# Label-conditioned layers, windowed attention and a top-two mixture of experts

A Trainium2 kernel in Tile, and a series of changes to it. Each change is traced through the code, then its result is given.

The kernel sorts 128 sequences by type label and works through them as 35 tiles of 128 rows, in nine groups of up to four tiles. Each group is a Python generator; `weave` starts one every 16 rounds and advances every live generator by one `yield` per round, older groups first, so several groups overlap in the code order. Pool gathers rows and per-label weights and scatters results to the DRAM tiles `x2o` and `xs`, SP loads the `wiwo` weights, and PE, ACT and DVE do the matmuls, activations and normalisations. A second phase runs 71 blocks of `xs` through the chosen expert and scatters them to `ybuf`, and a last loop adds the three parts. Semaphores follow from the tile accesses, `after` adds waits for scattered rows, and the `bufs` of each tag bound how far groups run ahead.

## The inputs

The reference program's inputs, by name, type and shape:

~~~text
x: float32 [128, 32, 128]
itok_B_0_8: int32 [128]
itok_B_0_2: int32 [128]
L0_cond_W1: float32 [10, 128, 32]
L0_cond_b1: float32 [10, 32]
L0_cond_W2: float32 [10, 32, 128]
L0_cond_b2: float32 [10, 128]
L0_cond_gamma: float32 [10, 128]
L0_cond_beta: float32 [10, 128]
L0_ffn_w_gate: float32 [512, 128]
L0_ffn_w_up: float32 [512, 128]
L0_ffn_w_down: float32 [128, 512]
L1_cond_wi: float32 [5, 128, 512]
L1_cond_wo: float32 [5, 512, 128]
L1_cond_swi: float32 [2, 128, 512]
L1_cond_swo: float32 [2, 512, 128]
L1_cond_g1: float32 [384, 128]
L1_cond_g2: float32 [128, 3]
L1_ffn_ln1_g: float32 [128]
L1_ffn_ln1_b: float32 [128]
L1_ffn_w_qkv: float32 [128, 384]
L1_ffn_b_qkv: float32 [384]
L1_ffn_w_o: float32 [128, 128]
L1_ffn_b_o: float32 [128]
L1_ffn_ln2_g: float32 [128]
L1_ffn_ln2_b: float32 [128]
L1_ffn_gate_w: float32 [128, 8]
L1_ffn_gate_b: float32 [8]
L1_ffn_W1: float32 [8, 128, 512]
L1_ffn_b1: float32 [8, 512]
L1_ffn_W2: float32 [8, 512, 128]
L1_ffn_b2: float32 [8, 128]
~~~

## The kernel

This version passes the check below.

~~~python
from contextlib import ExitStack, nullcontext
import concourse.bass as bass
import concourse.tile as tile
from concourse import mybir
from concourse._compat import with_exitstack
F32 = mybir.dt.float32
BF16 = mybir.dt.bfloat16
I32 = mybir.dt.int32
U32 = mybir.dt.uint32
F32R = mybir.dt.float32r
AF = mybir.ActivationFunctionType
ALU = mybir.AluOpType
AX = mybir.AxisListType
P = 128
D = 128
F = 512
NB = 128
NTOK = 4096
NT = 35
GS = 4
NE = 8
CAPR = 4096 + 640
NBLK = 71
EVERY = 16
LABELS = None
XR = 130
BIGI = 1000000
MAGIC = 12582912.0
EPS = 1e-5
C_ID = 0
C_TRI = 128
C_M32 = 256
C_BLK = 384
C_MB = 512
C_MH = 516
C_PM = 520
C_PD = 521
C_PI = 522
C_M16 = 524
C_I8 = 528
C_I35 = 536
C_T4 = 571
C_LANG = 608
C_I140 = 704
C_BO = 844
C_NM = 972
C_EB = 1100
C_I71 = 1108
C_N = 1180
def _const():
    import numpy as np
    c = np.zeros((P, C_N), np.float32)
    p = np.arange(P)
    c[:, C_ID : C_ID + P] = np.eye(P)
    c[:, C_TRI : C_TRI + P] = p[:, None] < p[None, :]
    c[:, C_M32 : C_M32 + P] = p[None, :] // 32
    c[:16, C_BLK : C_BLK + P] = (np.arange(16) % 4)[:, None] == (p // 32)[None, :]
    c[:, C_MB : C_MB + 4] = (p // 32)[:, None] == np.arange(4)[None, :]
    c[:, C_MH : C_MH + 4] = ((p // 8) % 4)[:, None] == np.arange(4)[None, :]
    c[:, C_PM] = p % 32
    c[:, C_PD] = p // 32
    c[:, C_PI] = p
    c[:16, C_M16 : C_M16 + 4] = (np.arange(16) // 4)[:, None] == np.arange(4)[None, :]
    c[:, C_I8 : C_I8 + 8] = np.arange(8)
    c[:, C_I35 : C_I35 + 35] = np.arange(35)
    c[:, C_T4 : C_T4 + 35] = 4 * np.arange(35)
    c[:, C_LANG : C_LANG + 96] = -1.0
    for s in (0, 32, 64):
        c[:, C_LANG + s : C_LANG + s + 10] = np.arange(10)
    c[:, C_I140 : C_I140 + 140] = np.arange(140)
    for s in (10, 42, 74):
        c[s, C_BO : C_BO + P] = 1.0
    c[:4, C_NM : C_NM + P] = np.where((p // 32)[None, :] == np.arange(4)[:, None], 0.0, -1e30)
    c[:, C_EB : C_EB + 8] = np.arange(8) * CAPR
    c[:, C_I71 : C_I71 + 71] = np.arange(71)
    return c
@with_exitstack
def kernel_body(
    ctx: ExitStack,
    tc: tile.TileContext,
    x: bass.AP,
    lang: bass.AP,
    typ: bass.AP,
    l0tab: bass.AP,
    biasr: bass.AP,
    wffn: bass.AP,
    wiwo: bass.AP,
    sw: bass.AP,
    g1p: bass.AP,
    wqkv: bass.AP,
    wo4: bass.AP,
    moew: bass.AP,
    misc: bass.AP,
    cst: bass.AP,
    out: bass.AP,
    dbg=None,
):
    nc = tc.nc
    pe, dve, act, pool, sp = nc.tensor, nc.vector, nc.scalar, nc.gpsimd, nc.sync
    ISQ = 1.0 / (8.0 ** 0.5)
    cp = ctx.enter_context(tc.tile_pool(name="cp", bufs=1))
    sm = ctx.enter_context(tc.tile_pool(name="sm", bufs=2))
    ph1 = ctx.enter_context(ExitStack())
    p1 = ph1.enter_context(tc.tile_pool(name="p1", bufs=1))
    p2 = ph1.enter_context(tc.tile_pool(name="p2", bufs=2))
    ps = ph1.enter_context(tc.tile_pool(name="ps", bufs=1, space=bass.MemoryType.PSUM))
    dp = ctx.enter_context(tc.tile_pool(name="dp", bufs=1, space=bass.MemoryType.DRAM))
    xs = dp.tile([NE * CAPR + P, XR], F32, name="xs")
    x2o = dp.tile([NTOK, D], F32, name="x2o")
    ybuf = dp.tile([2 * NTOK, D], F32, name="ybuf")
    uid = [0]
    PB = {"b": 3, "c": 2, "d": 2, "o": 1}
    def PS(tag="b", dt=F32):
        uid[0] += 1
        return ps.tile([P, 512 if dt == F32 else 1024], dt, tag=tag, name=f"ps{uid[0]}", bufs=PB[tag])
    def sb(pl, shape, dt=F32, tag=None, **kw):
        uid[0] += 1
        return pl.tile(shape, dt, tag=tag, name=f"{tag}_{uid[0]}", **kw)
    def mm(o, l, r, s=True, e=True):
        return pe.matmul(o, l, r, start=s, stop=e)
    def after(ins, prev):
        for q in prev:
            tc.add_manual_dep(
                ins.ins,
                q.ins.name,
                mybir.DependencyInfo(mybir.DependencyClass.Sync, mybir.DependencyReason.DATA),
                reason="scattered rows",
            )
    def disjoint(ins, prev):
        for q in prev:
            tc.declare_no_dep(ins.ins, q.ins, reason="disjoint rows")
    def behind(lst, k):
        return tc.issue_after(lst[-k].ins) if len(lst) >= k else nullcontext()
    wld = []
    c = cp.tile([P, C_N], F32, name="cst_sb")
    lab = cp.tile([P, 2], I32, name="lab")
    sp.dma_start(lab[:, 0:1], lang)
    sp.dma_start(lab[:, 1:2], typ)
    sp.dma_start(c, cst)
    wf = p1.tile([P, 3 * F], F32, name="wf", tag="pr")
    sp.dma_start(wf, wffn)
    bt = p1.tile([96, 384], F32, name="bt", tag="bt")
    pool.memset(bt, 0.0)
    for s in (0, 32, 64):
        sp.dma_start(bt[s : s + 11, :], biasr)
    mi = cp.tile([P, 26], F32, name="mi")
    sp.dma_start(mi, misc)
    wsi = p1.tile([P, 2 * F], F32, name="wsi", tag="hs")
    sp.dma_start(wsi, sw[:, 0 : 2 * F])
    wso = cp.tile([P, 2 * F], F32, name="wso")
    sp.dma_start(wso, sw[:, 2 * F : 4 * F])
    swh = cp.tile([P, 2 * F], F32R, name="swh")
    swl = cp.tile([P, 2 * F], F32R, name="swl")
    wg1 = cp.tile([P, 3 * D], F32, name="wg1")
    sp.dma_start(wg1, g1p)
    wq = cp.tile([P, 3 * D], F32, name="wq")
    sp.dma_start(wq, wqkv)
    wo = cp.tile([P, 4 * D], F32, name="wo")
    sp.dma_start(wo, wo4)
    BQ, BK, BV, G1, B1, G2, B2 = range(7)
    GW, GB, W2G = 7, 15, 23
    ident = c[:, C_ID : C_ID + P]
    identb = cp.tile([P, P], BF16, name="identb")
    dve.tensor_copy(identb, ident)
    trib = cp.tile([P, P], BF16, name="trib")
    dve.tensor_copy(trib, c[:, C_TRI : C_TRI + P])
    ones = cp.tile([P, P], F32, name="ones")
    pool.memset(ones, 1.0)
    onesb = cp.tile([P, P], BF16, name="onesb")
    pool.memset(onesb, 1.0)
    bob = cp.tile([96, P], BF16, name="bob")
    dve.tensor_copy(bob, c[0:96, C_BO : C_BO + P])
    nmb = cp.tile([4, P], BF16, name="nmb")
    dve.tensor_copy(nmb, c[0:4, C_NM : C_NM + P])
    blkb = cp.tile([4, P], BF16, name="blkb")
    dve.tensor_copy(blkb, c[0:4, C_BLK : C_BLK + P])
    mhalf = cp.tile([P, GS], F32, name="mhalf")
    pool.memset(mhalf, -0.5)
    ebase = cp.tile([P, GS], F32, name="ebase")
    pool.memset(ebase, 2.718281828459045)
    labf = cp.tile([P, 2], F32, name="labf")
    dve.tensor_copy(labf, lab)
    oht = cp.tile([P, 5], F32, name="oht")
    dve.tensor_scalar(oht, c[:, C_I8 : C_I8 + 5], labf[:, 1:2], None, ALU.is_equal)
    psa = PS()
    mm(psa[:, 0:5], c[:, C_TRI : C_TRI + P], oht)
    mm(psa[:, 8:13], ones, oht)
    pc = cp.tile([P, 5], F32, name="pc")
    dve.tensor_scalar(pc, psa[:, 8:13], 0.25, 0.375, ALU.mult, ALU.add)
    dve.tensor_scalar(pc, pc, MAGIC, None, ALU.add)
    dve.tensor_scalar(pc, pc, MAGIC, 4.0, ALU.subtract, ALU.mult)
    st5 = cp.tile([P, 6], F32, name="st5")
    dve.memset(st5[:, 0:1], 0.0)
    for e in range(5):
        dve.tensor_add(st5[:, e + 1 : e + 2], st5[:, e : e + 1], pc[:, e : e + 1])
    rk = cp.tile([P, 5], F32, name="rk")
    dve.tensor_add(rk, psa[:, 0:5], st5[:, 0:5])
    dve.tensor_mul(rk, rk, oht)
    pos = cp.tile([P, 4], F32, name="pos")
    dve.tensor_reduce(pos[:, 0:1], rk, AX.X, ALU.add)
    dve.tensor_scalar(pos[:, 1:2], pos[:, 0:1], 0.25, -0.375, ALU.mult, ALU.add)
    dve.tensor_scalar(pos[:, 1:2], pos[:, 1:2], MAGIC, None, ALU.add)
    dve.tensor_scalar(pos[:, 1:2], pos[:, 1:2], MAGIC, None, ALU.subtract)
    dve.scalar_tensor_tensor(pos[:, 2:3], pos[:, 1:2], -4.0, pos[:, 0:1], ALU.mult, ALU.add)
    selq = cp.tile([P, P], F32, name="selq")
    dve.tensor_scalar(selq, c[:, C_M32 : C_M32 + P], pos[:, 2:3], None, ALU.is_equal)
    et = cp.tile([P, 3, NT], F32, name="et")
    dve.tensor_scalar(et[:, 2, :], c[:, C_I35 : C_I35 + NT], pos[:, 1:2], None, ALU.is_equal)
    dve.tensor_scalar(et[:, 0, :], et[:, 2, :], c[:, C_PI : C_PI + 1], None, ALU.mult)
    dve.tensor_scalar(et[:, 1, :], et[:, 2, :], labf[:, 0:1], None, ALU.mult)
    psb = PS()
    mm(psb[:, 0 : 3 * NT], selq, et.rearrange("p a t -> p (a t)"))
    xif = cp.tile([P, NT], F32, name="xif")
    dve.tensor_scalar(xif, psb[:, 0:NT], 32.0, c[:, C_PM : C_PM + 1], ALU.mult, ALU.add)
    xidx = cp.tile([P, NT], I32, name="xidx")
    dve.tensor_copy(xidx, xif)
    widx = cp.tile([P, NT], I32, name="widx")
    dve.tensor_scalar(widx, psb[:, NT : 2 * NT], 32.0, c[:, C_PM : C_PM + 1], ALU.mult, ALU.add)
    valid = cp.tile([P, NT], F32, name="valid")
    dve.tensor_copy(valid, psb[:, 2 * NT : 3 * NT])
    inv = cp.tile([P, NT], F32, name="inv")
    dve.tensor_scalar(inv, valid, -float(BIGI), float(BIGI), ALU.mult, ALU.add)
    oidx = cp.tile([P, NT], I32, name="oidx")
    dve.tensor_add(oidx, xif, inv)
    te = cp.tile([P, NT], F32, name="te")
    dve.tensor_scalar(te, c[:, C_T4 : C_T4 + NT], st5[:, 1:2], None, ALU.is_ge)
    for e in range(2, 5):
        dve.scalar_tensor_tensor(te, c[:, C_T4 : C_T4 + NT], st5[:, e : e + 1], te, ALU.is_ge, ALU.add)
    tei = cp.tile([P, NT], I32, name="tei")
    dve.tensor_copy(tei, te)
    ohl = cp.tile([P, 96], F32, name="ohl")
    dve.tensor_scalar(ohl, c[:, C_LANG : C_LANG + 96], labf[:, 0:1], None, ALU.is_equal)
    pm = cp.tile([P, 4 * NT], F32, name="pm")
    dve.tensor_scalar(pm, c[:, C_I140 : C_I140 + 4 * NT], pos[:, 0:1], None, ALU.is_equal)
    psc = PS()
    mm(psc[0:96, 0 : 4 * NT], ohl, pm)
    ohs = cp.tile([96, 4 * NT], BF16, name="ohs")
    dve.tensor_copy(ohs, psc[0:96, 0 : 4 * NT])
    b3 = cp.tile([96, 384], BF16, name="b3")
    dve.tensor_copy(b3[0:32, :], bt[0:32, :])
    bh = p1.tile([96, 384], BF16, name="bh", tag="bh")
    for s in (32, 64):
        q = slice(s, s + 32)
        dve.tensor_copy(bh[q, :], bt[q, :])
        dve.tensor_sub(bt[q, :], bt[q, :], bh[q, :])
    dve.tensor_copy(b3[32:64, :], bt[32:64, :])
    dve.tensor_copy(bh[64:96, :], bt[64:96, :])
    dve.tensor_sub(b3[64:96, :], bt[64:96, :], bh[64:96, :])
    wt = cp.tile([P, 3 * F], BF16, name="wt")
    wm = cp.tile([P, 16], F32, name="wm")
    dve.tensor_reduce(wm[:, 0:3], wf.rearrange("p (a f) -> p a f", a=3), AX.X, ALU.add, apply_absolute_value=True)
    psd = PS()
    mm(psd[:, 0:3], ones, wm[:, 0:3])
    dve.tensor_scalar(wm[:, 3:6], psd[:, 0:3], 1.0 / (D * F), 1e-5, ALU.mult, ALU.max)
    dve.reciprocal(wm[:, 6:9], wm[:, 3:6])
    dve.tensor_scalar(wm[:, 9:12], wm[:, 3:6], 1.0 / 127.0, None, ALU.mult)
    for i in range(3):
        q = slice(i * F, (i + 1) * F)
        dve.tensor_scalar(wf[:, q], wf[:, q], wm[:, 6 + i : 7 + i], MAGIC, ALU.mult, ALU.add)
    dve.tensor_scalar(wf, wf, MAGIC, 1.0, ALU.subtract, ALU.min)
    dve.tensor_scalar(wt, wf, -1.0, None, ALU.max)
    act.copy(swh, wsi)
    dve.tensor_sub(swl, wsi, swh.bitcast(F32))
    bqm = cp.tile([P, 8], F32, name="bqm")
    dve.tensor_scalar(bqm[:, 0:4], c[:, C_MB : C_MB + 4], mi[:, BQ : BQ + 1], None, ALU.mult)
    dve.tensor_scalar(bqm[:, 4:8], c[:, C_MH : C_MH + 4], mi[:, BK : BK + 1], None, ALU.mult)
    def lnstats(src, n, tag):
        stt = sb(sm, [P, GS, 6], tag=tag + "s")
        mv = sb(sm, [P, GS, 2], tag=tag + "m")
        for j in range(n):
            dve.bn_stats(stt[:, j, :], src[:, j, :])
            dve.bn_aggr(mv[:, j, :], stt[:, j, :])
        r = sb(sm, [P, GS], tag=tag + "r")
        pool.tensor_scalar(r[:, 0:n], mv[:, 0:n, 1], EPS, 1.0, ALU.add, ALU.mult)
        pool.tensor_tensor(r[:, 0:n], r[:, 0:n], mhalf[:, 0:n], ALU.pow)
        return mv, r
    run = cp.tile([P, 1, 8], F32, name="run0")
    dve.tensor_copy(run[:, 0, :], c[:, C_EB : C_EB + 8])
    run = run[:, 0, :]
    xs_sc = []
    x2_sc = []
    fills = []
    zf = cp.tile([P, 4, XR], F32, name="zf")
    pool.memset(zf, 0.0)
    pool.memset(zf[:, :, XR - 1].bitcast(I32), BIGI)
    dmy = sp.dma_start(xs[NE * CAPR : NE * CAPR + P, :], zf[:, 0, :])
    NG = (NT + GS - 1) // GS
    st = {"run": run}
    def group(g):
        t0 = g * GS
        n = min(GS, NT - t0)
        N = n * P
        T = [slice(j * P, (j + 1) * P) for j in range(n)]
        xg = sb(p2, [P, GS, D], tag="xg")
        wg = sb(p2, [P, GS, 257], tag="wg")
        for j in range(n):
            t = t0 + j
            pool.indirect_dma_start(
                out=xg[:, j, :], out_offset=None, in_=x[:, :],
                in_offset=bass.IndirectOffsetOnAxis(ap=xidx[:, t : t + 1], axis=0),
            )
            if g and j % 2:
                yield
        for j in range(n):
            t = t0 + j
            pool.indirect_dma_start(
                out=wg[:, j, :], out_offset=None, in_=l0tab[:, :],
                in_offset=bass.IndirectOffsetOnAxis(ap=widx[:, t : t + 1], axis=0),
            )
            if g and j % 2:
                yield
        ohx = sb(p2, [96, F], BF16, tag="ohx")
        pool.tensor_scalar(
            ohx[:, 0:N].rearrange("p (s k) -> p s k", k=32),
            ohs[:, 4 * t0 : 4 * (t0 + n)].unsqueeze(2).to_broadcast([96, 4 * n, 32]),
            1.0, 0.0, ALU.mult, ALU.add,
        )
        yield
        yield
        pX = PS("b")
        for j in range(n):
            pe.transpose(pX[:, T[j]], xg[:, j, :], ident)
        xT = sb(p1, [P, F], tag="xT")
        act.copy(xT[:, 0:N], pX[:, 0:N])
        pW = PS("b")
        for j in range(n):
            pe.transpose(pW[:, T[j]], wg[:, j, 0:D], ident)
        w1T = sb(p1, [P, F], tag="w1T")
        act.copy(w1T[:, 0:N], pW[:, 0:N])
        yield
        pH = PS("b")
        for j in range(n):
            mm(pH[:, T[j]], w1T[:, T[j]], xT[:, T[j]], True, False)
            mm(pH[:, T[j]], nmb, blkb, False, True)
        hT = sb(p1, [P, F], tag="hT")
        for j in range(n):
            act.activation(hT[:, T[j]], pH[:, T[j]], AF.Relu, bias=wg[:, j, 256:257])
        yield
        pY = PS("b")
        for j in range(n):
            mm(pY[:, T[j]], hT[:, T[j]], wg[:, j, D : 2 * D], True, False)
            mm(pY[:, T[j]], ohx[:, T[j]], b3[:, 0:D], False, True)
        y = sb(p1, [P, GS, D], tag="y")
        dve.tensor_add(y[:, 0:n, :], pY[:, 0:N].rearrange("p (j d) -> p j d", d=D), xg[:, 0:n, :])
        mv, rs = lnstats(y, n, "l0")
        yield
        for jj in range(0, n, 2):
            pG = PS("b")
            for j in range(jj, min(jj + 2, n)):
                mm(pG[:, (j - jj) * 256 : (j - jj) * 256 + 256], ohx[:, T[j]], b3[:, D : 3 * D])
            for j in range(jj, min(jj + 2, n)):
                o = (j - jj) * 256
                dve.scalar_tensor_tensor(y[:, j, :], y[:, j, :], mv[:, j, 0:1], pG[:, o : o + D], ALU.subtract, ALU.mult)
                dve.scalar_tensor_tensor(y[:, j, :], y[:, j, :], rs[:, j : j + 1], pG[:, o + D : o + 256], ALU.mult, ALU.add)
        yield
        s1 = sb(sm, [P, 6, GS], tag="s1")
        dve.tensor_reduce(s1[:, 0, 0:n], y[:, 0:n, :], AX.X, ALU.max, apply_absolute_value=True)
        dve.tensor_scalar(s1[:, 0, 0:n], s1[:, 0, 0:n], 1e-5, None, ALU.max)
        dve.reciprocal(s1[:, 1, 0:n], s1[:, 0, 0:n])
        dve.tensor_scalar(s1[:, 1, 0:n], s1[:, 1, 0:n], 127.0, None, ALU.mult)
        dve.tensor_scalar(s1[:, 2, 0:n], s1[:, 0, 0:n], wm[:, 9:10], None, ALU.mult)
        dve.tensor_scalar(s1[:, 3, 0:n], s1[:, 0, 0:n], wm[:, 10:11], None, ALU.mult)
        for j in range(n):
            dve.tensor_scalar(y[:, j, :], y[:, j, :], s1[:, 1, j : j + 1], MAGIC, ALU.mult, ALU.add)
        yq = sb(p1, [P, GS, D], BF16, tag="yq")
        act.activation(yq[:, 0:n, :], y[:, 0:n, :], AF.Copy, bias=-MAGIC)
        yield
        pQ = PS("b", BF16)
        for j in range(n):
            pe.transpose(pQ[:, T[j]], yq[:, j, :], identb)
        qT = sb(p1, [P, F], BF16, tag="qT")
        dve.tensor_copy(qT[:, 0:N], pQ[:, 0:N])
        yield
        pr = sb(p1, [P, GS, F], tag="pr")
        s2 = sb(sm, [P, 4, GS], tag="s2")
        for j in range(n):
            pg = PS("b")
            mm(pg, qT[:, T[j]], wt[:, 0:F])
            pu = PS("b")
            mm(pu, qT[:, T[j]], wt[:, F : 2 * F])
            gt = sb(p2, [P, F], tag="gt")
            act.activation(gt, pg, AF.Silu, scale=s1[:, 2, j : j + 1])
            dve.tensor_mul(pr[:, j, :], pu, gt)
            dve.tensor_reduce(s2[:, 0, j : j + 1], pr[:, j, :], AX.X, ALU.max, apply_absolute_value=True)
            yield
        dve.tensor_mul(s2[:, 0, 0:n], s2[:, 0, 0:n], s1[:, 3, 0:n])
        dve.tensor_scalar(s2[:, 0, 0:n], s2[:, 0, 0:n], 1e-5, None, ALU.max)
        dve.reciprocal(s2[:, 1, 0:n], s2[:, 0, 0:n])
        dve.scalar_tensor_tensor(s2[:, 1, 0:n], s2[:, 1, 0:n], 127.0, s1[:, 3, 0:n], ALU.mult, ALU.mult)
        dve.tensor_scalar(s2[:, 2, 0:n], s2[:, 0, 0:n], wm[:, 11:12], None, ALU.mult)
        nqs = []
        for j in range(n):
            dve.tensor_scalar(pr[:, j, :], pr[:, j, :], s2[:, 1, j : j + 1], MAGIC, ALU.mult, ALU.add)
            nq = sb(p2, [P, F], BF16, tag="nq", bufs=4)
            pool.tensor_scalar(nq, pr[:, j, :], -MAGIC, 1.0, ALU.add, ALU.mult)
            nqs.append(nq)
        yield
        yield
        wld_ = []
        for j in range(n):
            w = sb(p2, [P, 2 * F], tag="wiwo", bufs=4)
            with behind(wld, 6):
                v = sp.value_load(tei[0:1, t0 + j : t0 + j + 1], min_val=0, max_val=4)
            wld.append(sp.dma_start(w, wiwo[bass.ds(v, 1), :, :].rearrange("a p f -> p (a f)")))
            wld_.append(w)
        x1 = sb(p2, [P, GS, D], tag="x1", bufs=3)
        pD = PS("b")
        nTs = []
        for j in range(n + 1):
            if j < n:
                pN = PS("b", BF16)
                for k in range(4):
                    pe.transpose(pN[:, k * P : (k + 1) * P], nqs[j][:, k * P : (k + 1) * P], identb)
                nT = sb(p2, [P, F], BF16, tag="nT")
                act.copy(nT, pN[:, 0:F])
                nTs.append(nT)
            if j:
                for k in range(4):
                    mm(pD[:, T[j - 1]], nTs[j - 1][:, k * P : (k + 1) * P], wt[:, 2 * F + k * P : 2 * F + (k + 1) * P], k == 0, k == 3)
            yield
        for j in range(n):
            dve.scalar_tensor_tensor(x1[:, j, :], pD[:, T[j]], s2[:, 2, j : j + 1], xg[:, j, :], ALU.mult, ALU.add)
        if dbg:
            sp.dma_start(dbg["x1"][t0 * P : t0 * P + N].rearrange("(j p) d -> p j d", p=P), x1[:, 0:n, :])
        for _ in range(4 - n):
            yield
            yield
        yield
        pT = PS("c")
        for j in range(n):
            pe.transpose(pT[:, T[j]], x1[:, j, :], ident)
        x1T = sb(p1, [P, F], tag="x1T")
        act.copy(x1T[:, 0:N], pT[:, 0:N])
        xh = sb(p1, [P, F], F32R, tag="xh")
        dve.tensor_copy(xh[:, 0:N], x1T[:, 0:N])
        xl = sb(p1, [P, F], F32R, tag="xl")
        dve.tensor_sub(xl[:, 0:N], x1T[:, 0:N], xh[:, 0:N].bitcast(F32))
        yield
        hs = sb(p1, [P, 2, 4, F], tag="hs")
        hes = []
        E = sb(p1, [P, GS, 3 * D], tag="E")
        tk = sb(sm, [16, 3 * D], tag="tk")
        def eo1(j):
            ph = PS("c")
            for k in range(4):
                mm(ph[:, k * P : (k + 1) * P], wld_[j][:, k * P : (k + 1) * P], x1T[:, T[j]])
            he = sb(p2, [P, F], tag="he", bufs=3)
            act.activation(he, ph, AF.Relu)
            hes.append(he)
        for s in range(2):
            for k in range(4):
                ph = PS("c")
                q = slice(s * F + k * P, s * F + (k + 1) * P)
                mm(ph[:, 0:N], swl[:, q], xh[:, 0:N], True, False)
                mm(ph[:, 0:N], swh[:, q], xl[:, 0:N], False, False)
                mm(ph[:, 0:N], swh[:, q], xh[:, 0:N], False, True)
                act.activation(hs[:, s, k, 0:N], ph[:, 0:N], AF.Relu)
                if s and k in (0, 2):
                    eo1(k // 2)
                yield
        for j in range(n):
            pE = PS("c")
            for s in range(2):
                for k in range(4):
                    mm(pE[:, (s + 1) * D : (s + 2) * D], hs[:, s, k, T[j]], wso[:, s * F + k * P : s * F + (k + 1) * P], k == 0, k == 3)
            yield
            for k in range(4):
                mm(pE[:, 0:D], hes[j][:, k * P : (k + 1) * P], wld_[j][:, F + k * P : F + (k + 1) * P], k == 0, k == 3)
            act.copy(E[:, j, :], pE[:, 0 : 3 * D])
            sp.dma_start(tk[4 * j : 4 * j + 4, :], E[0:P:32, j, :])
            if j + 2 < n:
                eo1(j + 2)
            yield
        for _ in range(4 - n):
            yield
            yield
        yield
        yield
        m = 4 * n
        pk = PS("c")
        for i in range(3):
            pe.transpose(pk[:, i * 16 : i * 16 + m], tk[0:m, i * D : (i + 1) * D], ident[0:m, 0:m])
        tkT = sb(sm, [P, 48], tag="tkT")
        for i in range(3):
            dve.tensor_copy(tkT[:, i * 16 : i * 16 + m], pk[:, i * 16 : i * 16 + m])
        yield
        pk = PS("c")
        for i in range(3):
            mm(pk[0:m, 0:D], tkT[:, i * 16 : i * 16 + m], wg1[:, i * D : (i + 1) * D], i == 0, i == 2)
        gh = sb(sm, [16, D], tag="gh")
        dve.tensor_scalar(gh[0:m, :], pk[0:m, 0:D], 0.0, None, ALU.max)
        yield
        pk = PS("c")
        pe.transpose(pk[:, 0:m], gh[0:m, :], ident[0:m, 0:m])
        ghT = sb(sm, [P, 16], tag="ghT")
        dve.tensor_copy(ghT[:, 0:m], pk[:, 0:m])
        yield
        pk = PS("c")
        mm(pk[0:m, 0:3], ghT[:, 0:m], mi[:, W2G : W2G + 3])
        gs = sb(sm, [16, 16], tag="gs")
        dve.tensor_reduce(gs[0:m, 0:1], pk[0:m, 0:3], AX.X, ALU.max, negate=True)
        dve.tensor_scalar(gs[0:m, 1:4], pk[0:m, 0:3], gs[0:m, 0:1], None, ALU.add)
        pool.tensor_tensor(gs[0:m, 1:4], ebase[0:m, 0:3], gs[0:m, 1:4], ALU.pow)
        dve.tensor_reduce(gs[0:m, 4:5], gs[0:m, 1:4], AX.X, ALU.add)
        dve.reciprocal(gs[0:m, 5:6], gs[0:m, 4:5])
        dve.tensor_scalar(gs[0:m, 1:4], gs[0:m, 1:4], gs[0:m, 5:6], None, ALU.mult)
        gm = sb(sm, [16, GS, 3], tag="gm")
        dve.tensor_mul(
            gm[0:m],
            gs[0:m, 1:4].unsqueeze(1).to_broadcast([m, GS, 3]),
            c[0:m, C_M16 : C_M16 + GS].unsqueeze(2).to_broadcast([m, GS, 3]),
        )
        yield
        pk = PS("c")
        mm(pk[:, 0:12], c[0:m, C_BLK : C_BLK + P], gm[0:m].rearrange("p a b -> p (a b)"))
        wk = sb(sm, [P, GS, 3], tag="wk")
        dve.tensor_copy(wk.rearrange("p a b -> p (a b)"), pk[:, 0:12])
        z = sb(p2, [P, GS, D], tag="z")
        for j in range(n):
            dve.tensor_scalar(z[:, j, :], E[:, j, 0:D], wk[:, j, 0:1], None, ALU.mult)
            dve.scalar_tensor_tensor(z[:, j, :], E[:, j, D : 2 * D], wk[:, j, 1:2], z[:, j, :], ALU.mult, ALU.add)
            dve.scalar_tensor_tensor(z[:, j, :], E[:, j, 2 * D : 3 * D], wk[:, j, 2:3], z[:, j, :], ALU.mult, ALU.add)
        if dbg:
            sp.dma_start(dbg["z"][t0 * P : t0 * P + N].rearrange("(j p) d -> p j d", p=P), z[:, 0:n, :])
        mv, rs = lnstats(z, n, "l1")
        zn = sb(p1, [P, GS, D], tag="zn")
        for j in range(n):
            dve.tensor_scalar(zn[:, j, :], z[:, j, :], mv[:, j, 0:1], rs[:, j : j + 1], ALU.subtract, ALU.mult)
        yield
        yield
        yield
        pT = PS("d")
        for j in range(n):
            pe.transpose(pT[:, T[j]], zn[:, j, :], ident)
        zT = sb(p1, [P, F], tag="zT")
        act.activation(zT[:, 0:N], pT[:, 0:N], AF.Identity, bias=mi[:, B1 : B1 + 1], scale=mi[:, G1 : G1 + 1])
        yield
        pq = PS("d")
        mm(pq[:, 0:N], wq[:, 0:D], zT[:, 0:N])
        qm = sb(p1, [P, 4, F], tag="qm")
        for i in range(4):
            act.activation(qm[:, i, 0:N], pq[:, 0:N], AF.Identity, bias=bqm[:, i : i + 1], scale=c[:, C_MB + i : C_MB + i + 1])
        yield
        pk = PS("d")
        mm(pk[:, 0:N], wq[:, D : 2 * D], zT[:, 0:N])
        kb = sb(p1, [P, 4, F], tag="kb")
        for i in range(4):
            dve.tensor_scalar(kb[:, i, 0:N], pk[:, 0:N], c[:, C_MH + i : C_MH + i + 1], bqm[:, 4 + i : 5 + i], ALU.mult, ALU.add)
        yield
        pv = PS("d")
        for j in range(n):
            mm(pv[:, T[j]], zT[:, T[j]], wq[:, 2 * D : 3 * D])
        vm = sb(p1, [P, 4, F], tag="vm")
        yield
        for i in range(4):
            act.activation(vm[:, i, 0:N], pv[:, 0:N], AF.Copy, scale=c[:, C_MB + i : C_MB + i + 1])
        ATs = []
        Us = []
        pO = PS("o")
        for r in range(2 * n + 8):
            if r % 2 == 0 and r // 2 < n:
                j = r // 2
                pS = PS("d")
                for b in range(4):
                    tok = slice(j * P + 32 * b, j * P + 32 * b + 32)
                    for i in range(4):
                        mm(pS[32 * b : 32 * b + 32, i * P : (i + 1) * P], qm[:, i, tok], kb[:, :, tok])
                mx = sb(sm, [P, 3, 16], tag="mx")
                S3 = pS.rearrange("p (h k) -> p h k", k=32)
                dve.tensor_reduce(mx[:, 0, :], S3, AX.X, ALU.max)
                A = sb(p2, [P, F], tag="A")
                A3 = A.rearrange("p (h k) -> p h k", k=32)
                dve.tensor_tensor(A3, S3, mx[:, 0, :].unsqueeze(2).to_broadcast([P, 16, 32]), ALU.subtract)
                act.activation(A, A, AF.Exp, scale=ISQ)
                dve.tensor_reduce(mx[:, 1, :], A3, AX.X, ALU.add)
                dve.reciprocal(mx[:, 2, :], mx[:, 1, :])
                pool.tensor_tensor(A3, A3, mx[:, 2, :].unsqueeze(2).to_broadcast([P, 16, 32]), ALU.mult)
                AT = sb(p2, [P, F], tag="AT", bufs=3)
                dve.transpose(AT, A)
                ATs.append(AT)
            if r % 2 and 0 <= (r - 5) // 2 < n:
                j = (r - 5) // 2
                pU = PS("d")
                for i in range(4):
                    for b in range(4):
                        mm(pU[32 * i : 32 * i + 32, b * P : (b + 1) * P], vm[:, b, j * P + 32 * i : j * P + 32 * i + 32], ATs[j][:, i * P : (i + 1) * P])
                U = sb(p2, [P, 4, 4, 32], tag="U", bufs=3)
                act.activation(U.rearrange("p h b q -> p b h q"), pU.rearrange("p (b h q) -> p b h q", b=4, h=4), AF.Identity, bias=mi[:, BV : BV + 1])
                Us.append(U)
            if r % 2 and 0 <= (r - 7) // 2 < n:
                j = (r - 7) // 2
                for i in range(4):
                    mm(pO[:, T[j]], Us[j][:, i, :, :].rearrange("p b q -> p (b q)"), wo[:, i * D : (i + 1) * D], i == 0, False)
                mm(pO[:, T[j]], bob, b3[:, 0:D], False, True)
            yield
        for _ in range(4 - n):
            yield
            yield
        x2 = sb(p2, [P, GS, D], tag="x2")
        dve.tensor_add(x2[:, 0:n, :], pO[:, 0:N].rearrange("p (j d) -> p j d", d=D), z[:, 0:n, :])
        if dbg:
            sp.dma_start(dbg["x2"][t0 * P : t0 * P + N].rearrange("(j p) d -> p j d", p=P), x2[:, 0:n, :])
        mv, rs = lnstats(x2, n, "l2")
        row = sb(p2, [P, 2, GS, XR], tag="row")
        for j in range(n):
            dve.tensor_scalar(row[:, 0, j, 0:D], x2[:, j, :], mv[:, j, 0:1], rs[:, j : j + 1], ALU.subtract, ALU.mult)
        pool.tensor_scalar(row[:, 1, 0:n, 0:D], row[:, 0, 0:n, 0:D], 1.0, 0.0, ALU.mult, ALU.add)
        xb = sb(p1, [P, GS, D], tag="xb")
        pool.tensor_tensor(xb[:, 0:n, :], x1[:, 0:n, :], x2[:, 0:n, :], ALU.add)
        for j in range(n):
            t = t0 + j
            s = pool.indirect_dma_start(
                out=x2o[:, :], out_offset=bass.IndirectOffsetOnAxis(ap=oidx[:, t : t + 1], axis=0),
                in_=xb[:, j, :], in_offset=None, bounds_check=NTOK - 1, oob_is_err=False,
            )
            disjoint(s, x2_sc)
            x2_sc.append(s)
            if j % 2:
                yield
        yield
        pT = PS("d")
        for j in range(n):
            pe.transpose(pT[:, T[j]], row[:, 0, j, 0:D], ident)
        h2T = sb(p1, [P, F], tag="h2T")
        act.activation(h2T[:, 0:N], pT[:, 0:N], AF.Identity, bias=mi[:, B2 : B2 + 1], scale=mi[:, G2 : G2 + 1])
        yield
        pL = PS("d")
        for j in range(n):
            mm(pL[:, j * 8 : j * 8 + 8], h2T[:, T[j]], mi[:, GW : GW + 8])
        L = sb(sm, [P, GS, 8], tag="L")
        dve.tensor_add(L[:, 0:n, :], pL[:, 0 : 8 * n].rearrange("p (j e) -> p j e", e=8), mi[:, GB : GB + 8].unsqueeze(1).to_broadcast([P, n, 8]))
        mx8 = sb(sm, [P, GS, 8], tag="mx8")
        ix8 = sb(sm, [P, GS, 8], U32, tag="ix8")
        for j in range(n):
            dve.max(mx8[:, j, :], L[:, j, :])
            dve.max_index(ix8[:, j, :], mx8[:, j, :], L[:, j, :])
        ixf = sb(sm, [P, GS, 2], tag="ixf")
        dve.tensor_copy(ixf[:, 0:n, :], ix8[:, 0:n, 0:2])
        O = sb(sm, [P, 2, GS, 8], tag="O")
        for k in range(2):
            dve.tensor_tensor(
                O[:, k, 0:n, :],
                c[:, C_I8 : C_I8 + 8].unsqueeze(1).to_broadcast([P, n, 8]),
                ixf[:, 0:n, k].unsqueeze(2).to_broadcast([P, n, 8]),
                ALU.is_equal,
            )
        Ov = sb(sm, [P, GS, 8], tag="Ov")
        dve.tensor_add(Ov[:, 0:n, :], O[:, 0, 0:n, :], O[:, 1, 0:n, :])
        Ob = sb(sm, [P, GS, 8], BF16, tag="Ob")
        dve.tensor_mul(Ob[:, 0:n, :], Ov[:, 0:n, :], valid[:, t0 : t0 + n].unsqueeze(2).to_broadcast([P, n, 8]))
        e2 = sb(sm, [P, 4, GS], tag="e2")
        dve.tensor_sub(e2[:, 0, 0:n], mx8[:, 0:n, 1], mx8[:, 0:n, 0])
        pool.tensor_tensor(e2[:, 1, 0:n], ebase[:, 0:n], e2[:, 0, 0:n], ALU.pow)
        dve.tensor_scalar(e2[:, 2, 0:n], e2[:, 1, 0:n], 1.0, None, ALU.add)
        dve.reciprocal(e2[:, 3, 0:n], e2[:, 2, 0:n])
        dve.tensor_copy(row[:, 0, 0:n, D], e2[:, 3, 0:n])
        dve.tensor_mul(row[:, 1, 0:n, D], e2[:, 1, 0:n], e2[:, 3, 0:n])
        yield
        pR = PS("d")
        Obf = Ob[:, 0:n, :].rearrange("p j e -> p (j e)")
        mm(pR[:, 0 : 8 * n], trib, Obf)
        mm(pR[:, 32 : 32 + 8 * n], onesb, Obf)
        runs = sb(sm, [P, GS + 1, 8], tag="runs")
        dve.tensor_copy(runs[:, 0, :], st["run"])
        for j in range(n):
            dve.tensor_add(runs[:, j + 1, :], runs[:, j, :], pR[:, 32 + 8 * j : 40 + 8 * j])
        st["run"] = runs[:, n, :]
        RB = sb(sm, [P, GS, 8], tag="RB")
        dve.tensor_add(RB[:, 0:n, :], pR[:, 0 : 8 * n].rearrange("p (j e) -> p j e", e=8), runs[:, 0:n, :])
        ds_ = sb(sm, [P, 2, GS], tag="ds")
        dsi = sb(sm, [P, 2, GS], I32, tag="dsi")
        for k in range(2):
            dve.tensor_mul(O[:, k, 0:n, :], O[:, k, 0:n, :], RB[:, 0:n, :])
            dve.tensor_reduce(ds_[:, k, 0:n], O[:, k, 0:n, :], AX.X, ALU.add)
            dve.tensor_add(dsi[:, k, 0:n], ds_[:, k, 0:n], inv[:, t0 : t0 + n])
            dve.tensor_scalar(row[:, k, 0:n, D + 1].bitcast(I32), xif[:, t0 : t0 + n], float(k * NTOK), None, ALU.add)
        for j in range(n):
            for k in range(2):
                s = pool.indirect_dma_start(
                    out=xs[:, :], out_offset=bass.IndirectOffsetOnAxis(ap=dsi[:, k, j : j + 1], axis=0),
                    in_=row[:, k, j, :], in_offset=None, bounds_check=NE * CAPR - 1, oob_is_err=False,
                )
                disjoint(s, xs_sc + [dmy])
                after(s, fills)
                xs_sc.append(s)
            yield
        if g == NG - 2:
            ri = sm.tile([P, 8], I32, name="ri", tag="ri")
            dve.tensor_copy(ri, st["run"])
            for e in range(NE):
                v = sp.value_load(ri[0:1, e : e + 1], min_val=0, max_val=e * CAPR + NTOK)
                f = sp.dma_start(xs[bass.ds(v, 4 * P), :].rearrange("(p k) d -> p (k d)", p=P), zf.rearrange("p k d -> p (k d)"))
                disjoint(f, xs_sc + fills + [dmy])
                fills.append(f)
        yield
    def weave(gens, every):
        live = []
        k = 0
        while gens or live:
            if gens and k % every == 0:
                live.append(gens.pop(0))
            for q in list(live):
                if LABELS is not None:
                    LABELS.append((nc.next_id(), q.__name__, q.gi_frame.f_locals.get("g", q.gi_frame.f_locals.get("i")), q.gi_frame.f_lineno, k))
                try:
                    next(q)
                except StopIteration:
                    live.remove(q)
            k += 1
    weave([group(g) for g in range(NG)], EVERY)
    run = st["run"]
    ph1.close()
    mc = ctx.enter_context(tc.tile_pool(name="mc", bufs=1, reuse_waits="tile"))
    m2 = ctx.enter_context(tc.tile_pool(name="m2", bufs=2, reuse_waits="tile"))
    m3 = ctx.enter_context(tc.tile_pool(name="m3", bufs=4, reuse_waits="tile"))
    mp = ctx.enter_context(tc.tile_pool(name="mp", bufs=8, space=bass.MemoryType.PSUM, reuse_waits="tile"))
    wmoe = mc.tile([P, NE, 1156], F32, name="wmoe")
    for e in range(NE):
        sp.dma_start(wmoe[:, e, :], moew[e])
    bk = mc.tile([P, 3, 8], F32, name="bk")
    dve.tensor_sub(bk[:, 0, :], run, c[:, C_EB : C_EB + 8])
    dve.tensor_scalar(bk[:, 0, :], bk[:, 0, :], 1.0 / P, 127.5 / 256.0, ALU.mult, ALU.add)
    dve.tensor_scalar(bk[:, 0, :], bk[:, 0, :], MAGIC, None, ALU.add)
    dve.tensor_scalar(bk[:, 0, :], bk[:, 0, :], MAGIC, None, ALU.subtract)
    dve.tensor_copy(bk[:, 1, 0:1], bk[:, 0, 0:1])
    for e in range(1, 8):
        dve.tensor_add(bk[:, 1, e : e + 1], bk[:, 1, e - 1 : e], bk[:, 0, e : e + 1])
    dve.tensor_scalar(bk[:, 2, :], bk[:, 0, :], -float(P), float(CAPR), ALU.mult, ALU.add)
    be = mc.tile([P, 3, NBLK], F32, name="be")
    i71 = c[:, C_I71 : C_I71 + NBLK]
    dve.tensor_scalar(be[:, 0, :], i71, bk[:, 1, 0:1], None, ALU.is_ge)
    dve.tensor_scalar(be[:, 1, :], be[:, 0, :], bk[:, 2, 0:1], None, ALU.mult)
    for e in range(1, 8):
        dve.tensor_scalar(be[:, 2, :], i71, bk[:, 1, e : e + 1], None, ALU.is_ge)
        dve.tensor_add(be[:, 0, :], be[:, 0, :], be[:, 2, :])
        dve.scalar_tensor_tensor(be[:, 1, :], be[:, 2, :], bk[:, 2, e : e + 1], be[:, 1, :], ALU.mult, ALU.add)
    dve.scalar_tensor_tensor(be[:, 1, :], i71, float(P), be[:, 1, :], ALU.mult, ALU.add)
    bei = mc.tile([P, 2, NBLK], I32, name="bei")
    dve.tensor_scalar(bei[:, 0, :], be[:, 0, :], 7.0, None, ALU.min)
    dve.tensor_scalar(bei[:, 1, :], be[:, 1, :], float(NE * CAPR), None, ALU.min)
    y_sc = []
    xld = []
    wcp = []
    def block(i):
        xb = sb(m3, [P, XR], tag="mxb", bufs=12)
        with behind(xld, 6):
            v = sp.value_load(bei[0:1, 1, i : i + 1], min_val=0, max_val=NE * CAPR)
        ld = sp.dma_start(xb, xs[bass.ds(v, P), :])
        xld.append(ld)
        if i == 0:
            after(ld, xs_sc + fills + [dmy])
        w = sb(m3, [P, 1156], tag="mw")
        with behind(wcp, 4):
            ve = dve.value_load(bei[0:1, 0, i : i + 1], min_val=0, max_val=7)
        wcp.append(dve.tensor_copy(w, wmoe[:, bass.ds(ve, 1), :].rearrange("p a f -> p (a f)")))
        yield
        yield
        pT = mp.tile([P, 512], F32, tag="mp", name=f"pT{i}")
        pe.transpose(pT[:, 0:P], xb[:, 0:D], ident)
        hT = sb(m3, [P, P], tag="mhT")
        act.activation(hT, pT[:, 0:P], AF.Identity, bias=mi[:, B2 : B2 + 1], scale=mi[:, G2 : G2 + 1])
        yield
        ph = mp.tile([P, 512], F32, tag="mp", name=f"ph{i}")
        for k in range(4):
            mm(ph[:, k * P : (k + 1) * P], w[:, k * P : (k + 1) * P], hT)
        h = sb(m3, [P, F], tag="mh")
        for k in range(4):
            act.activation(h[:, k * P : (k + 1) * P], ph[:, k * P : (k + 1) * P], AF.Relu, bias=w[:, 1152 + k : 1153 + k])
        yield
        yield
        py = mp.tile([P, 512], F32, tag="mp", name=f"py{i}")
        for k in range(4):
            mm(py[:, 0:D], h[:, k * P : (k + 1) * P], w[:, F + k * P : F + (k + 1) * P], k == 0, k == 3)
        yt = sb(m3, [P, D], tag="myt", bufs=8)
        dve.tensor_add(yt, py[:, 0:D], w[:, 1024:1152])
        act.activation(yt, yt, AF.Copy, scale=xb[:, D : D + 1])
        s = pool.indirect_dma_start(
            out=ybuf[:, :], out_offset=bass.IndirectOffsetOnAxis(ap=xb[:, D + 1 : D + 2].bitcast(I32), axis=0),
            in_=yt, in_offset=None, bounds_check=2 * NTOK - 1, oob_is_err=False,
        )
        disjoint(s, y_sc)
        y_sc.append(s)
        yield
    weave([block(i) for i in range(NBLK)], 1)
    for q in range(8):
        a = sb(m2, [P, F], tag="ta", bufs=8)
        b = sb(m2, [P, F], tag="tb")
        d = sb(m2, [P, F], tag="td")
        ld = sp.dma_start(a, x2o[q * 512 : (q + 1) * 512, :].rearrange("(p k) d -> p (k d)", p=P))
        if q == 0:
            after(ld, x2_sc)
        ld = sp.dma_start(b, ybuf[q * 512 : (q + 1) * 512, :].rearrange("(p k) d -> p (k d)", p=P))
        if q == 0:
            after(ld, y_sc)
        sp.dma_start(d, ybuf[NTOK + q * 512 : NTOK + (q + 1) * 512, :].rearrange("(p k) d -> p (k d)", p=P))
        dve.tensor_add(a, a, b)
        dve.tensor_add(a, a, d)
        sp.dma_start(out.rearrange("b s d -> (b s) d")[q * 512 : (q + 1) * 512, :].rearrange("(p k) d -> p (k d)", p=P), a)
def _pack(inputs):
    import numpy as np
    a = {k: np.asarray(v) for k, v in inputs.items()}
    r = {}
    r["x"] = a["x"].reshape(NTOK, D)
    r["lang"] = a["itok_B_0_8"].reshape(NB, 1)
    r["typ"] = a["itok_B_0_2"].reshape(NB, 1)
    w1 = a["L0_cond_W1"].transpose(0, 2, 1).reshape(320, D)
    w2 = a["L0_cond_W2"].reshape(320, D)
    r["l0tab"] = np.concatenate([w1, w2, a["L0_cond_b1"].reshape(320, 1)], 1)
    z = np.zeros((1, 256), np.float32)
    r["biasr"] = np.concatenate(
        [
            np.concatenate([a["L0_cond_b2"], a["L0_cond_gamma"], a["L0_cond_beta"]], 1),
            np.concatenate([a["L1_ffn_b_o"].reshape(1, D), z], 1),
        ],
        0,
    )
    def chunk(w):
        return w.reshape(4, P, D).transpose(1, 0, 2).reshape(P, 4 * D)
    r["wffn"] = np.concatenate([a["L0_ffn_w_gate"].T, a["L0_ffn_w_up"].T, chunk(a["L0_ffn_w_down"].T)], 1)
    r["wiwo"] = np.stack([np.concatenate([a["L1_cond_wi"][e], chunk(a["L1_cond_wo"][e])], 1) for e in range(5)])
    r["sw"] = np.concatenate([a["L1_cond_swi"][0], a["L1_cond_swi"][1], chunk(a["L1_cond_swo"][0]), chunk(a["L1_cond_swo"][1])], 1)
    r["g1p"] = a["L1_cond_g1"].reshape(3, P, D).transpose(1, 0, 2).reshape(P, 3 * D)
    r["wqkv"] = a["L1_ffn_w_qkv"]
    wo4 = np.zeros((P, 4, D), np.float32)
    for i in range(4):
        sel = (np.arange(P) // 8) % 4 == i
        wo4[sel, i, :] = a["L1_ffn_w_o"][sel]
    r["wo4"] = wo4.reshape(P, 4 * D)
    r["moew"] = np.stack(
        [
            np.concatenate(
                [
                    a["L1_ffn_W1"][e],
                    chunk(a["L1_ffn_W2"][e]),
                    np.broadcast_to(a["L1_ffn_b2"][e][None, :], (P, D)),
                    a["L1_ffn_b1"][e].reshape(4, P).T,
                ],
                1,
            )
            for e in range(NE)
        ]
    )
    col = [a["L1_ffn_b_qkv"].reshape(3, P).T]
    col += [a["L1_ffn_" + k].reshape(P, 1) for k in ("ln1_g", "ln1_b", "ln2_g", "ln2_b")]
    col += [a["L1_ffn_gate_w"], np.broadcast_to(a["L1_ffn_gate_b"][None, :], (P, NE)), a["L1_cond_g2"]]
    r["misc"] = np.concatenate(col, 1)
    r["cst"] = _const()
    return {k: np.ascontiguousarray(v) for k, v in r.items()}
_OUTS = [((128, 32, 128), "float32")]
def kernel(**inputs):
    import numpy as _np
    import concourse.bacc as _bacc
    import concourse.tile as _tile
    from concourse import mybir as _mybir
    from concourse.bass_utils import run_bass_kernel_spmd as _run
    nc = _bacc.Bacc("TRN2", target_bir_lowering=False, num_devices=1)
    arrays, args = {}, []
    for name, a in _pack(inputs).items():
        arrays[f"in_{name}_dram"] = a
        args.append(nc.dram_tensor(f"in_{name}_dram", a.shape, _mybir.dt.from_np(a.dtype), kind="ExternalInput").ap())
    for i, (shape, dtype) in enumerate(_OUTS):
        dt = _mybir.dt.from_np(_np.dtype(dtype))
        args.append(nc.dram_tensor(f"out_{i}_dram", shape, dt, kind="ExternalOutput").ap())
    with _tile.TileContext(nc, schedule_with_timeline_sim=True) as tc:
        kernel_body(tc, *args)
    r = _run(nc, [arrays], core_ids=[0])
    got = tuple(r.results[0][f"out_{i}_dram"] for i in range(len(_OUTS)))
    return got[0]
~~~

## The check

Each version is built for the chip and then run in the instruction-level simulator with its race detector on. The run must end, and the outputs must be finite and agree with the reference within bounds. A version can fail by a data race (a PSUM bank conflict among them), a semaphore race, a deadlock, NaN or inf, wrong values, a read of memory that it has not written, or a refusal by the build. The simulator fills memory that was never written with NaN and refuses most reads of bytes that still belong to an earlier tile. Tile gives a tile its slot at its first write; tiles of one tag take their slots in the order in which the code first writes them, while other ready work may be reordered; a deadlock over slots is found when the kernel is built.

## Change 1, to the kernel above

~~~diff
--- before.py
+++ after.py
@@ -23,6 +23,8 @@
 NBLK = 71
 EVERY = 16
 LABELS = None
+ET = mybir.EngineType
+MAN = [ET.Pool]
 XR = 130
 BIGI = 1000000
 MAGIC = 12582912.0
@@ -707,7 +709,8 @@
                 except StopIteration:
                     live.remove(q)
             k += 1
-    weave([group(g) for g in range(NG)], EVERY)
+    with tc.manual_schedule(engines=set(MAN)):
+        weave([group(g) for g in range(NG)], EVERY)
     run = st["run"]
     ph1.close()
     mc = ctx.enter_context(tc.tile_pool(name="mc", bufs=1, reuse_waits="tile"))
@@ -861,7 +864,7 @@
     for i, (shape, dtype) in enumerate(_OUTS):
         dt = _mybir.dt.from_np(_np.dtype(dtype))
         args.append(nc.dram_tensor(f"out_{i}_dram", shape, dt, kind="ExternalOutput").ap())
-    with _tile.TileContext(nc, schedule_with_timeline_sim=True) as tc:
+    with _tile.TileContext(nc) as tc:
         kernel_body(tc, *args)
     r = _run(nc, [arrays], core_ids=[0])
     got = tuple(r.results[0][f"out_{i}_dram"] for i in range(len(_OUTS)))
~~~

The group weave is wrapped in `tc.manual_schedule` for Pool alone, and the context is built without `schedule_with_timeline_sim=True`. Two things are to be checked: whether every Pool instruction, in code order, waits only on work that needs no later Pool instruction, and whether the write of `x1` can always get one of its three slots once Pool's read into `xb` is held to that order.

`set(MAN)` holds Pool alone. Pool's own slot writes look back in code. `xg` has two slots and is last read after 23 yields, while the group two later gathers at 32. A group's four `nq` tiles are read by yield 21, and the next group writes at 32, or 29 for group 8. `xb` is read by yield 71 and written again at 86, or 84. The other Pool inputs, such as `mv` in `lnstats` and `A3`, are written by earlier lines, so Pool never waits on its own later work through them. The `wiwo` loads of group g + 1 at 16g + 34 may wait for group g's reads up to yield 40, but SP and PE are free, and Pool meets the loaded weights only in group g + 1's `gs` power, later still.

In groups 3 to 7 `x1` is written at round 16g + 23, and the add into `xb` of group g − 3 stands at 16g + 22, or at 66 for group 3. Group 8 has `n` = 3 and writes after 19 yields, at round 147, while group 5's add stands at round 150. DVE is free, so `dve.tensor_add(x2...)` of group 5 can go before that write. No Pool instruction ahead of group 5's add needs group 8's `x1`; group 8's own `gs` power stands at round 172. The add runs, the slot frees and the write follows.

Verdict: it passes the check.

Result: the version passed the check.

## Change 2, to the kernel above

~~~diff
--- before.py
+++ after.py
@@ -23,6 +23,8 @@
 NBLK = 71
 EVERY = 16
 LABELS = None
+ET = mybir.EngineType
+MAN = [ET.Pool, ET.DVE]
 XR = 130
 BIGI = 1000000
 MAGIC = 12582912.0
@@ -861,7 +863,7 @@
     for i, (shape, dtype) in enumerate(_OUTS):
         dt = _mybir.dt.from_np(_np.dtype(dtype))
         args.append(nc.dram_tensor(f"out_{i}_dram", shape, dt, kind="ExternalOutput").ap())
-    with _tile.TileContext(nc, schedule_with_timeline_sim=True) as tc:
+    with _tile.TileContext(nc) as tc:
         kernel_body(tc, *args)
     r = _run(nc, [arrays], core_ids=[0])
     got = tuple(r.results[0][f"out_{i}_dram"] for i in range(len(_OUTS)))
~~~

The change adds the module names `ET` and `MAN` and builds the context without `schedule_with_timeline_sim=True`. Two things are to be checked: whether `MAN` reaches no call that fixes an engine's order, and whether the slots of tags such as `x1` and the `behind` and `after` edges still give a buildable, race-free order when the scheduler ranks work without the timeline simulation.

The group call is still the plain line `weave([group(g) for g in range(NG)], EVERY)`, and `MAN` is a module list beside it. Every engine's order is therefore left to the scheduler, on the same traced dependencies.

Tags are first written in code order, so the earliest unplaced instruction can wait only on a slot whose last reader stands later in code. That occurs for `x1` of group 8, written at round 147 against group 5's `xb` add at round 150. It also occurs for `wiwo`: group g + 1 loads at round 16g + 34, and group g reads its tiles until yields 34, 36, 38 and 40; group 8 loads three rounds sooner. In the block weave it occurs for `mw`: block i + 4 copies its `w` at round i + 4, and block i reads its own until round i + 5. Those readers need nothing from the waiting writes: `eo1(0)` of group g + 1 stands at 16g + 45, or 16g + 43 for group 8, group 8's next step after `x1` is at round 150, behind group 5, and block i + 4 first reads its `w` at round i + 7.

`behind(wld, 6)` points to an earlier load, and `after(s, fills)` from round 200 to fills at 191. Semaphores come from these dependencies whatever the ranking, so the order is buildable and free of races.

Verdict: it passes the check.

Result: the version passed the check.

## Change 3, on top of change 1

~~~diff
--- before.py
+++ after.py
@@ -864,7 +864,7 @@
     for i, (shape, dtype) in enumerate(_OUTS):
         dt = _mybir.dt.from_np(_np.dtype(dtype))
         args.append(nc.dram_tensor(f"out_{i}_dram", shape, dt, kind="ExternalOutput").ap())
-    with _tile.TileContext(nc) as tc:
+    with _tile.TileContext(nc, schedule_with_timeline_sim=True) as tc:
         kernel_body(tc, *args)
     r = _run(nc, [arrays], core_ids=[0])
     got = tuple(r.results[0][f"out_{i}_dram"] for i in range(len(_OUTS)))
~~~

The change restores `schedule_with_timeline_sim=True` on the context while the group weave stays under `tc.manual_schedule` for Pool. Two things are to be checked: whether the scheduler keeps Pool in code order and can place all other work around it when ranked by the timeline simulation, and whether each `x1` write gets one of three slots after the `xb` add that frees it.

Pool's order is the code order; the ranking only picks among ready instructions of the other engines and cannot cross a dependency. Pool's waits go back in code: `lnstats` reads `mv` after `dve.bn_aggr`, the `A3` product follows `dve.reciprocal`, and group 8's `xs` scatters at round 200 follow the SP fills at round 191. The `wiwo` loads of group g + 1 at round 16g + 34 may wait for group g's reads up to yield 40. SP and PE are unfixed, and the Pool work behind those reads stands before the loads' first reader, `eo1(0)` at 16g + 45, or 16g + 43 for group 8, so Pool closes no circle through that wait.

In groups 3 to 7 `x1` of group g is written at round 16g + 23, one round after the `xb` add of group g − 3, or five rounds for group 3. Group 8, with three tiles, writes at round 147, and group 5's add stands at round 150. That add reads `x2` and `x1` of group 5 only, and DVE may place the `x2` addition first. Pool reaches group 8's `gs` power only at round 172, so the add at round 150 is not behind it and frees the slot under any ranking.

Verdict: it passes the check.

Result: the version passed the check.

## Change 4, on top of change 1

~~~diff
--- before.py
+++ after.py
@@ -405,7 +405,7 @@
                 v = sp.value_load(tei[0:1, t0 + j : t0 + j + 1], min_val=0, max_val=4)
             wld.append(sp.dma_start(w, wiwo[bass.ds(v, 1), :, :].rearrange("a p f -> p (a f)")))
             wld_.append(w)
-        x1 = sb(p2, [P, GS, D], tag="x1", bufs=3)
+        x1 = sb(p2, [P, GS, D], tag="x1", bufs=4)
         pD = PS("b")
         nTs = []
         for j in range(n + 1):
~~~

The change gives the tag `x1` four buffers in place of three, with Pool still in code order during the group weave. Two things are to be checked: whether the Pool order lets each `xb` add read its `x1` before that slot is needed again, and whether the pools open in the first phase fit in SBUF with the larger `x1`.

In groups 1 to 7 `x1` of group g is written at round 16g + 23 and read by the Pool add into `xb` at 16g + 70. Group 8, with `n` = 3, writes at round 147; with four slots it needs the one of group 4, whose add stands at round 134. For groups 5 to 7 the add of group g − 4 stands at 16g + 6, and for group 4 at 66. Pool's code order therefore frees each slot before its next write.

The pools are sized before any order matters. The Trainium skill's page "SBUF — State Buffer" leaves 208 KiB of a trn2 partition, 212,992 bytes, beside the DMA scratch. With tiles rounded to 32 bytes, `cp` uses 34,144, `sm` 9,280 and `p1` 82,176, in which `bt` and `bh` keep 1,536 and 768 of their own. At most 87,392 remain.

`p2` asks for 16,384 in `wiwo`, 8,320 in `row`, 8,256 in `wg`, 47,104 in the eleven smaller tags and 4 × 2,048 in `x1`: 88,256 bytes. It lacks at least 864 bytes, so the pool cannot be placed and the build refuses it.

Verdict: the build refuses it.

Result: the version was refused by the build.

~~~text
ValueError: Not enough space for pool "p2" with 86.1875 kb per partition, max_allocated=0 in MemoryType.SB. There was 85.1875 kb per partition left
  Pool allocated at kernel.py:107
  line 868, in kernel: kernel_body(tc, *args)
~~~

## Change 5, on top of change 3

~~~diff
--- before.py
+++ after.py
@@ -24,7 +24,7 @@
 EVERY = 16
 LABELS = None
 ET = mybir.EngineType
-MAN = [ET.Pool]
+MAN = [ET.Pool, ET.DVE]
 XR = 130
 BIGI = 1000000
 MAGIC = 12582912.0
~~~

The change adds DVE to `MAN`, so that both Pool and DVE follow code order during the group weave. Two things are to be checked: whether the Pool and DVE orders agree wherever one waits on the other, as in `lnstats`, and whether each DVE write of `x1`, the shorter last group's included, gets one of three slots without needing a later DVE instruction.

In `lnstats` DVE writes `mv` with `dve.bn_aggr`, Pool turns it into `r`, and the DVE lines that read `rs` come later in code. The `A3` product on Pool likewise stands between `dve.reciprocal` and `dve.transpose(AT, A)`. In both places each engine waits on earlier code, so the two orders agree.

`x1` has three slots. In groups 1 to 7 it is written after 23 yields and read by the add into `xb` after 70, so in groups 4 to 7 group g's write follows group g − 3's add by one round. Group 8 has `n` = 3 and reaches its write after only 19 yields, at round 128 + 19 = 147. Groups 5, 6 and 7 hold the slots then, and their adds stand at rounds 150, 166 and 182.

DVE stops at group 8's `dve.scalar_tensor_tensor(x1[:, j, :], pD[:, T[j]], ...)` until group 5's slot frees. That needs the Pool add into `xb`, which reads `x2` of group 5. `dve.tensor_add(x2...)` for group 5 stands at round 150, behind the stopped write in DVE's fixed order. The circle closes with zero slots free.

Verdict: it deadlocks.

Result: the version deadlocked.

~~~text
DeadlockException: Deadlock detected!
Tile x1_1083_5948 (needed by I-6062, InstTensorScalarPtr from kernel.py::424) is waiting for a slot of tag 'x1' of pool 'p2' (bufs=3); all of that tag's slots are held by x1_648_3599, x1_798_4420, x1_948_5244.
If the tiles on a line above must be live at the same time, raise bufs= for their tag or give some of them another tag.
  line 867, in kernel: with _tile.TileContext(nc, schedule_with_timeline_sim=True) as tc:
~~~
